# A change to a kernel

A Trainium2 kernel in raw Bass. Each change is traced through the code before it is run; then its result is given, and at the end why.

## The inputs

The reference program's inputs, by name, type and shape:

~~~text
L0_attn_X: float32 [8, 256, 256]
L0_attn_Wq: float32 [256, 256]
L0_attn_bq: float32 [256]
L0_attn_Wk: float32 [256, 256]
L0_attn_bk: float32 [256]
L0_attn_Wv: float32 [256, 256]
L0_attn_bv: float32 [256]
L0_attn_Wo: float32 [256, 256]
L0_attn_bo: float32 [256]
L0_ffn_gate_w: float32 [14, 256]
L0_ffn_cls_w: float32 [14, 256]
L0_ffn_extra_scale: float32 [14]
L0_ffn_extra_bias: float32 [14]
L0_ffn_wg: float32 [14, 176, 256]
L0_ffn_wu: float32 [14, 176, 256]
L0_ffn_wd: float32 [14, 256, 176]
L0_ffn_sg: float32 [352, 256]
L0_ffn_su: float32 [352, 256]
L0_ffn_sd: float32 [256, 352]
L0_c: float32 [8, 256]
L0_wmod: float32 [256, 1536]
~~~

## The kernel

This version passes the check below. Parts that the changes do not touch are left out, as marked.

~~~python
from contextlib import ExitStack
import concourse.bass as bass
import concourse.mybir as mybir
import numpy as np
F32, F32R, I32, U32 = mybir.dt.float32, mybir.dt.float32r, mybir.dt.int32, mybir.dt.uint32
ACT = mybir.ActivationFunctionType
ALU = mybir.AluOpType
AX = mybir.AxisListType
ds = bass.ds
P = 128
BATCH, SEQ, HID = 8, 256, 256
HEADS, HDIM = 16, 16
T = BATCH * SEQ
TILES = T // P
TPB = SEQ // P
KC = HID // P
EXPERTS, INTER, SHARED = 14, 176, 352
HALF = INTER // 2
HPAD = 96
BLOCKS = (2 * T + EXPERTS * (P - 1)) // P
SLOTS = BLOCKS * P
EARLY_SUMS = BATCH - 2
assert 4 * (EARLY_SUMS + 1) <= BLOCKS
CHUNK = 512
CT = CHUNK // P
CHUNKS = T // CHUNK
TABLE_PARTS = 4
PARTS = 3 * HDIM
STACK = PARTS + 2
ROWS_OF = 64
PAIRS = HEADS // 2
STACKS = 4
LEAD = 23
MOVED = 6 * 16
WARM_UP = 28
MOD_STEPS = (4, 6, 8)
FIRST = 18
GATHERS = 8
EPS = 1e-5
HEAD = 4
ROUTED = 6
SHARED_ROWS = [P, P, SHARED - 2 * P]
X_CHUNKS = ((0, 2), (2, 4), (4, 8), (8, 16))
X_CHUNK_OF = (0, 1, 2, 2, 3, 3, 3, 3)
def adaln_block(nc, x_d, bqk_d, wq_d, wk_d, wv_d, bv_d, wo_d, bo_d, route_d, escale_d, ebias_d,
                wgu_d, wd_d, sgu_d, sd_d, ct_d, wmod_d, out_d):
    mod_scr = nc.dram_tensor("mod_scr", (BATCH, 4 * HID), F32, kind="Internal").ap()
    h2_rows = nc.dram_tensor("h2_rows", (T, HID), F32, kind="Internal").ap()
    chosen = nc.dram_tensor("chosen", (1 + 2 * T + SLOTS, HID), F32, kind="Internal").ap()
    ctx = ExitStack()
    phase1, phase2 = ExitStack(), ExitStack()
    def sb(name, shape, dt=F32, where=None):
        return (where or ctx).enter_context(nc.sbuf_tensor(name, shape, dt))
    def flag(name):
        return ctx.enter_context(nc.semaphore(name))
    with ctx:
# ... lines 57 to 59 left out
        with nc.sbuf_tensor("at_pos", [P, 2 * TILES, P], F32R) as at_pos:
            with nc.sbuf_tensor("in_block", [P, 2 * TILES, BLOCKS + 1], F32R) as in_block:
                pass
        with nc.sbuf_tensor("gathered", [P, GATHERS, HID], F32) as gathered:
# ... lines 64 to 76 left out
        def sb1(name, shape, dt=F32):
            return sb(name, shape, dt, phase1)
        stacks = [sb1(f"{side}st{i}", [P, PAIRS, SEQ], F32R) for i in range(STACKS - 1) for side in "qk"]
        with nc.sbuf_tensor("wmod", [P, KC, 6 * HID], F32) as wmod:
# ... lines 81 to 104 left out
        OT = sb1("OT", [P, 4, SEQ])
# ... lines 106 to 112 left out
        def sb2(name, shape, dt=F32):
            return sb(name, shape, dt, phase2)
# ... lines 115 to 136 left out
        before = sb2("before", [P, EXPERTS + 1, EXPERTS])
# ... lines 138 to 159 left out
        bank = [ctx.enter_context(nc.psum_tensor(f"bank{i}", [P, 512], F32)) for i in range(8)]
        ST, SM, PV = bank[0:2], bank[2:4], bank[4]
        A, B, C = bank[5], bank[6], bank[7]
        MOD_ROWS = (A, C, C)
        GATE_UP, DOWN, COUNTS, TABLE = (bank[0:2], bank[4:6]), bank[6:8], bank[2], bank[3]
        ROWS, GU, PROD, OUT = bank[0:2], bank[2:4], bank[4:6], bank[6:8]
        def h2T(k, tokens):
            half = (h2Ta, h2Tb)[tokens.start // (T // 2)]
            return half[:, k, tokens.start % (T // 2):(tokens.stop - 1) % (T // 2) + 1]
# ... lines 169 to 193 left out
        psMax, max_done = flag("psMax"), flag("max_done")
# ... lines 195 to 222 left out
        LAST = BATCH - 1
        def after(eng, done, n):
            if n > 0:
                eng.wait_ge(done, n)
        def move_part(eng, stack, split, i, done):
            for e in range(2):
                row = ROWS_OF * e + i
                eng.dma_start(stack[row:row + 3 * HDIM - 2:3].bitcast(F32),
                              split[:, e, :].bitcast(F32)).then_inc(done, 16)
        def in_stack(eng, moved, b):
            eng.wait_ge(moved[b % STACKS], MOVED * (b // STACKS + 1))
        def split_free(eng, moved, b):
            if b >= 2:
                in_stack(eng, moved, 0 if b == 2 else b - 1)
        def split_of(b):
            return (other_hi, other_lo) if b == 1 else (qk_hi[:], qk_lo[:])
        def q_bank(b):
            return ST[0] if b == 1 else A
        def k_bank(b):
            return ST[1] if b == 1 else B
        def m_bank(b):
            return C if b == 0 else A
        def maxima_at(step):
            if step < LEAD - FIRST:
                return (FIRST + 2 * step, FIRST + 2 * step + 1)
            return (step + LEAD,) if step + LEAD < BATCH * HEADS else ()
        def gate_times_up(eng, j):
            c, m = j // 3, j % 3
            rows = SHARED_ROWS[m]
            eng.wait_ge(gu_evac, HEAD + 2 * (j + 1))
            if j > 0:
                eng.wait_ge(sg_mul, j)
            eng.tensor_tensor(sgT[c % 2][0:rows, m, :], sgT[c % 2][0:rows, m, :], sup[j % 2][0:rows, :], ALU.mult
                              ).then_inc(sg_mul, 1)
        def blocks(eng, body):
            for n in range(BLOCKS):
                batch = n // 4 - 1
                body(n, n % 4, BLOCKS - 1 - n, batch if 0 <= batch < EARLY_SUMS else None)
# ... lines 261 to 265 left out
            def load_x(q):
                first, last = X_CHUNKS[q]
                sp.dma_start(x[:, first:last, :], x_d[first * P:last * P, :].rearrange("(t p) d -> p t d", p=P)
                             ).then_inc(x_in[q], 16)
# ... lines 270 to 277 left out
            def move_queries(b):
                after(sp, psS, HEADS * (b - STACKS + 1))
                if b == STACKS - 1:
                    sp.wait_ge(ps_mod, 3)
                hi, lo = split_of(b)
                sp.wait_ge(q_hi, 2 * (b + 1))
                for i in (1, 2):
                    move_part(sp, qst[b % STACKS], hi[:, 0:2], i, moved_q[b % STACKS])
                sp.wait_ge(q_lo, 2 * (b + 1))
                move_part(sp, qst[b % STACKS], lo[:, 0:2], 0, moved_q[b % STACKS])
            def move_keys(b):
                after(sp, psS, HEADS * (b - STACKS + 1))
                sp.wait_ge(keys_set, min(b + 1, STACKS))
                hi, lo = split_of(b)
                sp.wait_ge(k_hi, 2 * (b + 1))
                for i in (0, 1):
                    move_part(sp, kst[b % STACKS], hi[:, 2:4], i, moved_k[b % STACKS])
                sp.wait_ge(k_lo, 2 * (b + 1))
                move_part(sp, kst[b % STACKS], lo[:, 2:4], 2, moved_k[b % STACKS])
            def place_maxima(b):
                for done, part in ((m_hi, 0), (m_lo, 1)):
                    sp.wait_ge(done, b + 1)
                    sp.dma_start(qst[b % STACKS][PARTS + part:ROWS_OF + PARTS + part + 1:ROWS_OF].bitcast(F32),
                                 mrow[:, part, :].bitcast(F32)).then_inc(mrow_in, 16)
            def load_rows(b):
                after(sp, x1_done, b - 1)
                sp.dma_start(mod3[:, b:b + 1].rearrange("p b m d -> p (b m d)"), mod_scr[b:b + 1, 0:3 * HID].to_broadcast(
                    (P, 3 * HID))).then_inc(modb_in[b % 2], 16)
                sp.dma_start(gates[:, b:b + 1].rearrange("p b d -> p (b d)"), mod_scr[b:b + 1, 3 * HID:4 * HID].to_broadcast(
                    (P, HID))).then_inc(modb_in[b % 2], 16)
            def store_h2(b):
                sp.wait_ge(h2_done, b + 1)
                sp.dma_start(h2_rows[b * SEQ:(b + 1) * SEQ, :].rearrange("(t p) d -> p t d", p=P),
                             h2[:, b * TPB:(b + 1) * TPB, :]).then_inc(h2_out, 16)
# ... lines 312 to 331 left out
                    move_keys(b + 3)
                if b + 1 < BATCH:
                    place_maxima(b + 1)
                if b == 0:
                    sp.dma_start(route_w[:], route_d.rearrange("(k p) n -> p k n", p=P)).then_inc(shared_w_in, 16)
                    for m, rows in enumerate(SHARED_ROWS):
                        sp.dma_start(sd[0:rows, m, :], sd_d[m * P:m * P + rows, :]).then_inc(shared_w_in, 16)
                    sp.wait_ge(modr_done, 3)
                    sp.dma_start(mod_scr, modr[:, 2 * HID:6 * HID]).then_inc(mod_stored, 16)
                    sp.wait_ge(mod_stored, 16)
            load_rows(LAST)
            store_h2(LAST - 2)
            sp.wait_ge(x1_done, BATCH)
            sp.dma_start(wgu[:, 0], wgu_d[0:P]).then_inc(ffn_w_in, 16)
            for b in range(LAST - 1, BATCH):
                store_h2(b)
            sp.dma_start(wgu[:, 1], wgu_d[P:2 * P]).then_inc(ffn_w_in, 16)
            sp.wait_ge(wd_pads_done, 1)
            for s in range(2):
                sp.dma_start(wd[0:HALF, s], wd_d[:, s * HALF:(s + 1) * HALF, :].rearrange("e p n -> p e n")).then_inc(ffn_w_in, 16)
            for r in range(4):
                sp.wait_ge(ob_out[r], 16 * ((BLOCKS - r + 3) // 4))
            n = TILES // 4
            for q in range(4):
                for choice in range(2):
                    at = 1 + choice * T + q * n * P
                    sp.dma_start(picked[:, choice, q * n:(q + 1) * n, :],
                                 chosen[at:at + n * P, :].rearrange("(t p) d -> p t d", p=P)).then_inc(picked_in[q], 16)
            for t in range(0, TILES, 2):
                sp.wait_ge(result_done, t + 2)
                sp.dma_start(out_d[t * P:(t + 2) * P, :].rearrange("(t p) d -> p t d", p=P), x[:, t:t + 2, :]
                             ).then_inc(stored_out, 16)
            sp.wait_ge(stored_out, 8 * TILES)
        @block.tensor
        def _(pe):
            def modulation_columns():
                for n in range(2 * KC):
                    for k in range(KC):
                        mm = pe.matmul(C[:, n * BATCH:(n + 1) * BATCH], wmod[:, k, n * P:(n + 1) * P], siluc[:, k, :],
                                       start=(k == 0), stop=(k == KC - 1))
                mm.then_inc(ps_cols, 1)
            def modulation_rows(n):
                for k in range(KC):
                    mm = pe.matmul(MOD_ROWS[n][0:BATCH, :], siluc[:, k, :], wmod[:, k, n * 512:n * 512 + 512],
                                   start=(k == 0), stop=(k == KC - 1))
                mm.then_inc(ps_mod, 1)
            def turn_tokens(b, out):
                pe.wait_ge(z1_done, (b + 1) * 2)
                for t in range(TPB):
                    for k in range(KC):
                        mm = pe.transpose(out[:, k * SEQ + t * P:k * SEQ + t * P + P], z1[:, t, k * P:k * P + P], ident[:])
                mm.then_inc(psT, 1)
            def project(b, w, out, c):
                for k in range(KC):
                    mm = pe.matmul(out[:, c * SEQ:(c + 1) * SEQ], w[:, k, c * P:c * P + P], hT[b % 2][:, k, :],
                                   start=(k == 0), stop=(k == KC - 1))
                return mm
            def project_q(b):
                pe.wait_ge(hT_done, (b + 1) * 2)
                if b == 2:
                    pe.wait_ge(q_lo, 2)
                if b >= 3:
                    pe.wait_ge(m_lo, b - 1)
                for c in range(2):
                    mm = project(b, wq, q_bank(b), c)
                mm.then_inc(psQ, 1)
            def project_k(b):
                pe.wait_ge(hT_done, (b + 1) * 2)
                if b == 2:
                    pe.wait_ge(k_lo, 2)
                for c in range(2):
                    mm = project(b, wk, k_bank(b), c)
                mm.then_inc(psK, 1)
            def project_v(b, out):
                for t in range(TPB):
                    for k in range(KC):
                        mm = pe.matmul(out[:, t * HID:(t + 1) * HID], hT[b % 2][:, k, t * P:t * P + P], wv[:, k, :],
                                       start=(k == 0), stop=(k == KC - 1))
                mm.then_inc(psV, 1)
            def max_half(b, h, qt):
                e, pair = h % 2, h // 2
                if qt == 0:
                    if h == 0:
                        in_stack(pe, moved_q, b)
                        in_stack(pe, moved_k, b)
                    after(pe, max_done, b * HEADS + h - 1)
                rows = slice(ROWS_OF * e, ROWS_OF * e + PARTS)
                mm = pe.matmul(SM[e][:, qt * SEQ:(qt + 1) * SEQ], qst[b % STACKS][rows, pair, qt * P:qt * P + P],
                               kst[b % STACKS][rows, pair, :], start=True, stop=True)
                if qt == TPB - 1:
                    mm.then_inc(psMax, 1)
            def max_unit(m):
                max_half(m // HEADS, m % HEADS, 0)
                max_half(m // HEADS, m % HEADS, 1)
            def turn_maxima(b):
                pe.wait_ge(max_done, (b + 1) * HEADS)
                for qt in range(TPB):
                    mm = pe.transpose(m_bank(b)[0:HEADS, qt * P:(qt + 1) * P], mx[b % 2][:, qt, :], ident[:])
                mm.then_inc(psM, 1)
            def score_half(b, h, kt):
                e, pair = h % 2, h // 2
                if kt == 0:
                    if h == 0:
                        pe.wait_ge(mrow_in, 32 * (b + 1))
                    after(pe, exp_done, b * HEADS + h - 1)
                rows = slice(ROWS_OF * e, ROWS_OF * e + STACK)
                mm = pe.matmul(ST[e][:, kt * SEQ:(kt + 1) * SEQ], kst[b % STACKS][rows, pair, kt * P:kt * P + P],
                               qst[b % STACKS][rows, pair, :], start=True, stop=True)
                if kt == TPB - 1:
                    mm.then_inc(psS, 1)
            def weigh(b, g):
                if g == 0:
                    pe.wait_ge(v_done, b + 1)
                if g % 2 == 0:
                    after(pe, pv_evac, 2 * b + g // 2)
                pe.wait_ge(exp_done, b * HEADS + 4 * g + 4)
                for kt in range(TPB):
                    for j in range(4):
                        mm = pe.matmul(PV[32 * j:32 * j + 32, (g % 2) * SEQ:(g % 2 + 1) * SEQ],
                                       vst[b % 3][:, kt, 4 * g + j, :], probs[:, (g % 2) * 4 + j, kt, :],
                                       start=(kt == 0), stop=(kt == TPB - 1))
                mm.then_inc(psPV, 1)
            def turn_output(b):
                pe.wait_ge(pv_evac, (b + 1) * 2)
                after(pe, wo_evac, b)
                pe.wait_ge(m_lo, min(b + 2, BATCH))
                pe.wait_ge(q_lo, 2 * min(b + 4, BATCH))
                pe.wait_ge(mod_raw, 3)
                for qt, out in enumerate((C, A)):
                    for g in range(4):
                        mm = pe.transpose(out[:, g * P:(g + 1) * P], OT[:, g, qt * P:qt * P + P], ident[:])
                    mm.then_inc(psOT, 1)
            def turn_back(b):
                pe.wait_ge(on_done, (b + 1) * 2)
                for t in range(TPB):
                    for k in range(KC):
                        mm = pe.transpose(C[:, k * SEQ + t * P:k * SEQ + t * P + P], On[:, t, k * P:k * P + P], ident[:])
                mm.then_inc(psOnT, 1)
            def project_out(b):
                pe.wait_ge(onT_evac, b + 1)
                for t in range(TPB):
                    for k in range(KC):
                        mm = pe.matmul(C[:, t * HID:(t + 1) * HID], OnT[:, k, t * P:t * P + P], wo[:, k, :],
                                       start=(k == 0), stop=(k == KC - 1))
                mm.then_inc(psWo, 1)
            def turn_second(b):
                pe.wait_ge(h2_done, b + 1)
                if b == 0:
                    pe.wait_ge(max_done, BATCH * HEADS)
                else:
                    pe.wait_ge(h2T_done, b)
                for k in range(KC):
                    for t in range(TPB):
                        mm = pe.transpose(SM[0][:, k * SEQ + t * P:k * SEQ + t * P + P], h2[:, b * TPB + t, k * P:k * P + P], ident[:])
                mm.then_inc(psT2, 1)
            def router(b):
                if b == 0:
                    pe.wait_ge(shared_w_in, 16 * 4)
                pe.wait_ge(h2T_done, b + 1)
                after(pe, r_evac, b)
                for t in range(TPB):
                    at = (b * TPB + t) * P
                    for k in range(KC):
                        mm = pe.matmul(SM[1][:, t * 2 * EXPERTS:(t + 1) * 2 * EXPERTS], h2T(k, slice(at, at + P)),
                                       route_w[:, k, :], start=(k == 0), stop=(k == KC - 1))
                mm.then_inc(ps_r, 1)
            pe.wait_ge(ident_done, 1)
            for _ in range(WARM_UP):
                pe.transpose(A[:, 0:P], ident[:], ident[:])
            pe.wait_ge(siluc_step, 3)
            pe.wait_ge(wmod_in, 16)
            modulation_columns()
            turn_tokens(0, B)
            pe.wait_ge(wq_scaled, 1)
            project_q(0)
            pe.wait_ge(wk_in, 16)
            project_k(0)
            pe.wait_ge(cols_done, 3)
            turn_tokens(1, C)
            pe.wait_ge(wv_in, 16)
            project_v(0, PV)
            project_q(1)
            project_k(1)
            turn_tokens(2, C)
            max_unit(0)
            max_unit(1)
            pe.wait_ge(hT_done, 6)
            project_v(1, C)
            for m in range(2, HEADS):
                max_unit(m)
            pe.wait_ge(v_done, 2)
            turn_maxima(0)
            project_q(2)
            for m in range(HEADS, FIRST):
                max_unit(m)
            project_k(2)
            pe.wait_ge(q_lo, 4)
            pe.wait_ge(k_lo, 4)
            for b in range(BATCH):
                for h in range(HEADS):
                    ahead_of = maxima_at(b * HEADS + h)
                    for kt in range(TPB):
                        for m in ahead_of[:1]:
                            max_half(m // HEADS, m % HEADS, kt)
                        score_half(b, h, kt)
                    for m in ahead_of[1:]:
                        max_unit(m)
                    if h == 0 and b + 3 < BATCH:
                        pe.wait_ge(k_lo, 6)
                        after(pe, v_done, b + 2 if b >= 1 else 0)
                        turn_tokens(b + 3, B)
                    if h == 0 and b >= 1:
                        weigh(b - 1, 3)
                    if h == 2 and b + 3 < BATCH:
                        project_k(b + 3)
                    if h == 4 and b >= 1:
                        turn_output(b - 1)
                    if h in MOD_STEPS and b == 0:
                        n = MOD_STEPS.index(h)
                        if n == 0:
                            pe.wait_ge(wmod_rows_in, 16)
                            pe.wait_ge(q_lo, 6)
                            pe.wait_ge(m_lo, 1)
                        if n == 2:
                            pe.wait_ge(mod_raw, 2)
                        modulation_rows(n)
                    if h == 6:
                        weigh(b, 0)
                    if h == 8 and b >= 1:
                        turn_back(b - 1)
                    if h == 9 and b + 2 < BATCH:
                        pe.wait_ge(k_lo, 2 * min(b + 4, BATCH))
                        project_v(b + 2, B)
                    if h == 10 and b + 1 < BATCH:
                        after(pe, on_done, 2 * b)
                        pe.wait_ge(mod_raw, 1)
                        turn_maxima(b + 1)
                    if h == 10:
                        weigh(b, 1)
                    if b >= 1 and h == (12 if b < LAST else 10):
                        if b == 1:
                            pe.wait_ge(wo_in, 16)
                        project_out(b - 1)
                    if h == 13:
                        weigh(b, 2)
                    if h == 14 and b + 3 < BATCH:
                        project_q(b + 3)
                    if b == LAST - 1:
                        if h in (12, 14):
                            turn_second(h // 2 - 6)
                        if h in (13, 15):
                            router(h // 2 - 6)
                    if b == LAST:
                        if h in (0, 3, 7, 12):
                            turn_second((0, 3, 7, 12).index(h) + 2)
                        if h in (2, 5, 9, 13):
                            router((2, 5, 9, 13).index(h) + 2)
            weigh(LAST, 3)
            def gate_up(j, sides=(0, 1)):
                c, m = j // 3, j % 3
                rows = SHARED_ROWS[m]
                pe.wait_ge(h2T_done, (c + 1) * CT // TPB)
                if sides == (1,):
                    pass
                elif j < 2:
                    pe.wait_ge((exp_done, pv_evac)[j], BATCH * (HEADS, 2)[j])
                    pe.wait_ge(on_done, 2 * (BATCH - 1 + j))
                else:
                    pe.wait_ge(gu_evac, HEAD + 2 * (j - 1))
                for side in sides:
                    at = side * SHARED + m * P
                    for k in range(KC):
                        mm = pe.matmul(GATE_UP[j % 2][side][0:rows, :], sgu[:, k, at:at + rows],
                                       h2T(k, slice(c * CHUNK, (c + 1) * CHUNK)), start=(k == 0), stop=(k == KC - 1))
                if 1 in sides:
                    mm.then_inc(ps_gu, 1)
            def down(c):
                pe.wait_ge(sg_mul, 3 * (c + 1))
                if c == 0:
                    pe.wait_ge(wo_evac, BATCH)
                for half in range(2):
                    pe.wait_ge(z_evac, HEAD + 2 * (c - 1) + half + 1)
                    for t in range(2):
                        tok = (2 * half + t) * P
                        for m, rows in enumerate(SHARED_ROWS):
                            mm = pe.matmul(DOWN[half][:, t * HID:(t + 1) * HID], sgT[c % 2][0:rows, m, tok:tok + P],
                                           sd[0:rows, m, :], start=(m == 0), stop=(m == 2))
                    mm.then_inc(ps_dn, 1)
            pe.wait_ge(sgu_in, 16)
            turn_output(LAST)
            gate_up(0, sides=(0,))
            turn_back(LAST)
            project_out(LAST)
            gate_up(0, sides=(1,))
            turn_second(ROUTED)
            router(ROUTED)
            gate_up(1)
            turn_second(LAST)
            router(LAST)
            for j in range(2, 6):
                gate_up(j)
            down(0)
            gate_up(6)
            pe.wait_ge(masks_done, 2)
            pe.wait_ge(tri_step, 3)
            pe.matmul(COUNTS[:, 0:(TILES + 1) * EXPERTS], tri[:], masks[:].rearrange("p t e -> p (t e)"), start=True, stop=False)
            for t in range(TILES):
                mm = pe.matmul(COUNTS[:, (t + 1) * EXPERTS:(TILES + 1) * EXPERTS], ones[:],
                               masks[:, t:t + 1, :].to_broadcast((P, TILES - t, EXPERTS)), start=False, stop=(t == TILES - 1))
            mm.then_inc(ps_cnt, 1)
            gate_up(7)
            gate_up(8)
            down(1)
            for j in range(9, 12):
                gate_up(j)
            for i in range(2 * TILES):
                if i % (2 * TILES // TABLE_PARTS) == 0:
                    pe.wait_ge(tables_done, 2 * (i * TABLE_PARTS // (2 * TILES) + 1))
                mm = pe.matmul(TABLE[:, 0:BLOCKS + 1], at_pos[:, i, :], in_block[:, i, :], start=(i == 0), stop=(i == 2 * TILES - 1))
            mm.then_inc(ps_table, 1)
            down(2)
            pe.wait_ge(z_evac, HEAD + 2 * (CHUNKS - 1))
            pe.wait_ge(ffn_w_in, 64)
            pe.wait_ge(pads_done, 2)
            pe.wait_ge(slots_known, 1)
            def turn_rows(n):
                u, r = n % 2, n % GATHERS
                pe.wait_ge(hb_in[r], 16 * (n // GATHERS + 1))
                pe.wait_ge(hbT_done, HEAD + n - 1)
                for k in range(KC):
                    mm = pe.transpose(ROWS[u][:, k * P:(k + 1) * P], hb[r][:, k * P:(k + 1) * P], ident[:])
                mm.then_inc(psRows, 1)
            def expert(n):
                return pe.value_load(eid[0:1, ds(n, 1)], min_val=0, max_val=EXPERTS - 1)
            def expand(n, u, e):
                pe.wait_ge(hbT_done, HEAD + n + 1)
                pe.wait_ge(hg_done, HEAD + n - 1)
                for k in range(KC):
                    mm = pe.matmul(GU[u][:, 0:2 * INTER], hbT[u][:, k, :],
                                   wgu[:, k, ds(e, 1), :].rearrange("p o n -> p (o n)"), start=(k == 0), stop=(k == KC - 1))
                mm.then_inc(psGU, 1)
            def turn_product(n, u):
                pe.wait_ge(hg_done, HEAD + n + 1)
                pe.wait_ge(hgT_done, HEAD + n - 1)
                for s in range(2):
                    mm = pe.transpose(PROD[u][0:HPAD, s * P:(s + 1) * P], hg[u][:, s, :], ident[:])
                mm.then_inc(psProd, 1)
            def contract(n, u, e):
                pe.wait_ge(hgT_done, HEAD + n + 1)
                pe.wait_ge(ob_done, HEAD + n - 1)
                for s in range(2):
                    mm = pe.matmul(OUT[u][:, 0:HID], hgT[u][:, s, :],
                                   wd[:, s, ds(e, 1), :].rearrange("p o n -> p (o n)"), start=(s == 0), stop=(s == 1))
                mm.then_inc(psOut, 1)
            turn_rows(0)
            turn_rows(1)
            expand(0, 0, expert(0))
            def body(n, r, left, batch):
                u = r % 2
                if left >= 1:
                    e = expert(n + 1)
                if left >= 2:
                    turn_rows(n + 2)
                turn_product(n, u)
                if left >= 1:
                    expand(n + 1, 1 - u, e)
                contract(n, u, expert(n))
            blocks(pe, body)
            pe.wait_ge(ob_done, HEAD + BLOCKS)
            down(3)
        @block.scalar
        def _(act):
            act.dma_start(x[:, 0:2, :], x_d[0:2 * P, :].rearrange("(t p) d -> p t d", p=P)).then_inc(x_in[0], 16)
            act.dma_start(bqk[:], bqk_d).then_inc(bqk_in, 16)
            act.dma_start(wv[:], wv_d.rearrange("(k p) n -> p k n", p=P)).then_inc(wv_in, 16)
            act.dma_start(wo[:], wo_d.rearrange("(k p) n -> p k n", p=P)).then_inc(wo_in, 16)
            act.wait_ge(ct_in, 16)
            act.activation(esc[:], ct[:], ACT.Exp, scale=-1.0).then_inc(esc_done, 1)
            act.wait_ge(wq_in, 16)
            act.activation(wq[:], wq[:], ACT.Copy, scale=HDIM ** -0.5).then_inc(wq_scaled, 1)
            act.wait_ge(cols_done, 3)
            def modulate(b, turned):
                act.wait_ge(psT, b + 1)
                after(act, psV, b - 1)
                for k in range(KC):
                    act.activation(hT[b % 2][:, k, :], turned[:, k * SEQ:(k + 1) * SEQ], ACT.Identity,
                                   bias=sa[:, k, b:b + 1], scale=ca1[:, k, b:b + 1]).then_inc(hT_done, 1)
            def keep_q_hi(b):
                split_free(act, moved_q, b)
                act.wait_ge(psQ, b + 1)
                for c in range(2):
                    act.activation(split_of(b)[0][:, c, :], q_bank(b)[:, c * SEQ:(c + 1) * SEQ], ACT.Identity,
                                   bias=bqk[:, c:c + 1]).then_inc(q_hi, 1)
            def keep_k_hi(b):
                split_free(act, moved_k, b)
                act.wait_ge(psK, b + 1)
                for c in range(2):
                    act.activation(split_of(b)[0][:, 2 + c, :], k_bank(b)[:, c * SEQ:(c + 1) * SEQ], ACT.Identity,
                                   bias=bqk[:, 2 + c:3 + c]).then_inc(k_hi, 1)
            def keep_m_hi(b):
                after(act, mrow_in, 32 * b)
                act.wait_ge(psM, b + 1)
                act.activation(mrow[:, 0, :], m_bank(b)[0:HEADS, 0:SEQ], ACT.Copy, scale=-1.0).then_inc(m_hi, 1)
            def exponential(b, h):
                g, j = h // 4, h % 4
                act.wait_ge(psS, b * HEADS + (h + 1))
                if j == 0:
                    after(act, psPV, b * 4 + (g - 1))
                act.activation(probs[:, (g % 2) * 4 + j], ST[h % 2][:], ACT.Exp).then_inc(exp_done, 1)
            def keep_weighed(b, half):
                act.wait_ge(psPV, b * 4 + (2 * half + 2))
                after(act, psOT, b * 2)
                act.activation(OT[:, 2 * half:2 * half + 2, :], PV[:], ACT.Copy).then_inc(pv_evac, 1)
            def keep_turned_output(b):
                act.wait_ge(psOnT, b + 1)
                after(act, psWo, b)
                act.activation(OnT[:], C[:], ACT.Copy).then_inc(onT_evac, 1)
            def keep_modulation_row(n):
                act.wait_ge(ps_mod, n + 1)
                act.activation(modr[:, n * 512:(n + 1) * 512], MOD_ROWS[n][0:BATCH, :], ACT.Copy).then_inc(mod_raw, 1)
# ... lines 752 to 781 left out
            def keep_gate_up(j):
                c, m = j // 3, j % 3
                rows = SHARED_ROWS[m]
                act.wait_ge(ps_gu, j + 1)
                if m == 0:
                    act.wait_ge(ps_dn, HEAD + 2 * (c - 1))
                act.activation(sgT[c % 2][0:rows, m, :], GATE_UP[j % 2][0][0:rows, :], ACT.Silu).then_inc(gu_evac, 1)
                if j >= 2:
                    act.wait_ge(sg_mul, j - 1)
                act.activation(sup[j % 2][0:rows, :], GATE_UP[j % 2][1][0:rows, :], ACT.Copy).then_inc(gu_evac, 1)
            def keep_down(c):
                for half in range(2):
                    act.wait_ge(ps_dn, HEAD + c * 2 + half + 1)
                    act.activation(zsh[:, c * CT + 2 * half:c * CT + 2 * half + 2, :], DOWN[half][:], ACT.Copy).then_inc(z_evac, 1)
# ... lines 796 to 813 left out
            def keep_rows(n, u):
                act.wait_ge(psRows, n + 1)
                act.wait_ge(psGU, HEAD + n - 1)
                act.activation(hbT[u][:], ROWS[u][:, 0:HID], ACT.Copy).then_inc(hbT_done, 1)
            keep_rows(0, 0)
            keep_rows(1, 1)
            def body(n, r, left, batch):
                u = r % 2
                act.wait_ge(psGU, HEAD + n + 1)
                act.wait_ge(hg_done, HEAD + n - 1)
                act.activation(bsil[u][:], GU[u][:, 0:INTER], ACT.Silu).then_inc(bsil_done, 1)
                if left >= 2:
                    keep_rows(n + 2, u)
# ... lines 827 to 832 left out
        def _(dve):
            for i in range(2):
                dve.memset(kst[i][:].bitcast(F32), 1.0).then_inc(keys_set, 1)
            def statistics(b):
                tiles = range(b * TPB, (b + 1) * TPB)
                dve.wait_ge(x_in[X_CHUNK_OF[b]], 16)
                for t in tiles:
                    dve.bn_stats(stats[:, t, :], x[:, t, :]).then_inc(stat_step, 1)
                dve.wait_ge(stat_step, 4 * b + 2)
                for t in tiles:
                    dve.bn_aggr(mv[:, t, :], stats[:, t, :]).then_inc(stat_step, 1)
# ... lines 844 to 851 left out
            def normalise(b):
                dve.wait_ge(rstd_done, b + 1)
                after(dve, psT, b)
                for t in range(TPB):
                    at = b * TPB + t
                    dve.tensor_scalar(z1[:, t, :], x[:, at, :], mv[:, at, 0:1], rstd[:, at:at + 1],
                                      ALU.subtract, ALU.mult).then_inc(z1_done, 1)
            def modulation_columns():
                dve.wait_ge(ps_cols, 1)
                dve.tensor_copy(sa[:].rearrange("p k b -> p (k b)"), C[:, 0:KC * BATCH]).then_inc(cols_done, 1)
                dve.tensor_scalar(ca1[:].rearrange("p k b -> p (k b)"), C[:, KC * BATCH:2 * KC * BATCH], 1.0, None,
                                  ALU.add).then_inc(cols_done, 1)
                dve.wait_ge(bqk_in, 16)
                dve.tensor_scalar(bqk[:, 0:2], bqk[:, 0:2], HDIM ** -0.5, None, ALU.mult).then_inc(cols_done, 1)
            def modulation_rows():
                dve.wait_ge(mod_raw, 3)
                for n, at in enumerate((2 * HID, 5 * HID)):
                    g = modr[:, at:at + HID]
                    dve.tensor_scalar(sgn[:, n, :], g, 0.0, 2.0, ALU.is_ge, ALU.mult).then_inc(floor_step, 1)
                    dve.tensor_scalar(minus[:, n, :], g, -1.0, 0.25, ALU.mult, ALU.max).then_inc(floor_step, 1)
                    dve.wait_ge(floor_step, 3 * n + 2)
                    dve.tensor_tensor(g, g, minus[:, n, :], ALU.max).then_inc(floor_step, 1)
                    dve.wait_ge(floor_step, 3 * n + 3)
                    dve.scalar_tensor_tensor(out=g, in0=sgn[:, n, :], scalar=-1.0, in1=g, op0=ALU.add, op1=ALU.mult
                                             ).then_inc(modr_done, 1)
                dve.tensor_scalar(modr[:, 4 * HID:5 * HID], modr[:, 4 * HID:5 * HID], 1.0, None, ALU.add).then_inc(modr_done, 1)
            def keep_q_lo(b):
                dve.wait_ge(q_hi, 2 * (b + 1))
                split_free(dve, moved_q, b)
                for c in range(2):
                    dve.scalar_tensor_tensor(out=split_of(b)[1][:, c, :], in0=q_bank(b)[:, c * SEQ:(c + 1) * SEQ], scalar=bqk[:, c:c + 1],
                                             in1=split_of(b)[0][:, c, :].bitcast(F32), op0=ALU.add, op1=ALU.subtract).then_inc(q_lo, 1)
            def keep_k_lo(b):
                dve.wait_ge(k_hi, 2 * (b + 1))
                split_free(dve, moved_k, b)
                for c in range(2):
                    dve.scalar_tensor_tensor(out=split_of(b)[1][:, 2 + c, :], in0=k_bank(b)[:, c * SEQ:(c + 1) * SEQ], scalar=bqk[:, 2 + c:3 + c],
                                             in1=split_of(b)[0][:, 2 + c, :].bitcast(F32), op0=ALU.add, op1=ALU.subtract).then_inc(k_lo, 1)
            def keep_v(b, out):
                dve.wait_ge(psV, b + 1)
                after(dve, psPV, 4 * (b - 2))
                dve.tensor_tensor(vst[b % 3][:, :, :, 0:HDIM], out[:].rearrange("p (t h d) -> p t h d", t=TPB, h=HEADS),
                                  bvb[:].rearrange("p (o h d) -> p o h d", o=1, h=HEADS).to_broadcast((P, TPB, HEADS, HDIM)),
                                  ALU.add).then_inc(v_done, 1)
            def max_unit(m):
                b, h = m // HEADS, m % HEADS
                e, pair = h % 2, h // 2
                if h == 0:
                    after(dve, psM, b - 1)
                dve.wait_ge(psMax, m + 1)
                at = PAIRS * e + pair
                dve.tensor_reduce(mx[b % 2][:, :, at], SM[e][:].rearrange("p (t k) -> p t k", t=TPB),
                                  AX.X, ALU.max).then_inc(max_done, 1)
            def keep_m_lo(b):
                dve.wait_ge(m_hi, b + 1)
                after(dve, mrow_in, 32 * b)
                dve.scalar_tensor_tensor(out=mrow[:, 1, :], in0=m_bank(b)[0:HEADS, 0:SEQ], scalar=-1.0, in1=mrow[:, 0, :].bitcast(F32),
                                         op0=ALU.mult, op1=ALU.subtract).then_inc(m_lo, 1)
            def statistics2(b):
                dve.wait_ge(x1_done, b + 1)
                first, last = b * TPB, (b + 1) * TPB
                for t in range(first, last):
                    dve.bn_stats(stats[:, t, :], x[:, t, :]).then_inc(stat2_step, 1)
                dve.wait_ge(stat2_step, first + last)
                for t in range(first, last):
                    dve.bn_aggr(mv[:, t, :], stats[:, t, :]).then_inc(stat2_step, 1)
            def normalise2(b):
                dve.wait_ge(rstd2_done, 2 * b + 2)
                for t in range(b * TPB, (b + 1) * TPB):
                    dve.tensor_scalar(h2[:, t, :], x[:, t, :], mv[:, t, 0:1], rstd[:, t:t + 1],
                                      ALU.subtract, ALU.mult).then_inc(z2_done, 1)
            def weighed_by_sum(b, qt):
                dve.wait_ge(psOT, b * 2 + (qt + 1))
                heads = (C, A)[qt][:].rearrange("p (h d) -> p h d", h=HEADS)
                dve.reciprocal(rs[:, qt, :], heads[:, :, HDIM]).then_inc(rs_done, 1)
                dve.wait_ge(rs_done, b * 2 + (qt + 1))
                if qt == 0:
                    after(dve, psOnT, b)
                dve.tensor_tensor(On[:, qt, :].rearrange("p (h d) -> p h d", h=HEADS), heads[:, :, 0:HDIM],
                                  rs[:, qt, :].rearrange("p (h o) -> p h o", o=1).to_broadcast((P, HEADS, HDIM)),
                                  ALU.mult).then_inc(on_done, 1)
            def keep_attention(b):
                dve.wait_ge(psWo, b + 1)
                after(dve, x1_done, b)
                dve.tensor_tensor(att[:], C[:].rearrange("p (t d) -> p t d", t=TPB),
                                  bob[:].rearrange("p (o d) -> p o d", o=1).to_broadcast((P, TPB, HID)), ALU.add
                                  ).then_inc(wo_evac, 1)
            def residual(b):
                dve.wait_ge(modb_in[b % 2], (b // 2 + 1) * 32)
                dve.wait_ge(wo_evac, b + 1)
                dve.tensor_tensor(att[:], att[:], mod3[:, b:b + 1, 0, :].to_broadcast((P, TPB, HID)), ALU.mult).then_inc(ga_done, 1)
                dve.wait_ge(ga_done, b + 1)
                tiles = x[:, b * TPB:(b + 1) * TPB, :]
                dve.tensor_tensor(tiles, att[:], tiles, ALU.add).then_inc(x1_done, 1)
            def modulate2(b):
                tiles = h2[:, b * TPB:(b + 1) * TPB, :]
                dve.wait_ge(z2_done, TPB * (b + 1))
                dve.wait_ge(h2_done, b)
                dve.tensor_tensor(tiles, tiles, mod3[:, b:b + 1, 2, :].to_broadcast((P, TPB, HID)), ALU.mult).then_inc(h2_step, 1)
                dve.wait_ge(h2_step, b + 1)
                dve.tensor_tensor(tiles, tiles, mod3[:, b:b + 1, 1, :].to_broadcast((P, TPB, HID)), ALU.add).then_inc(h2_done, 1)
            def keep_turned(b):
                dve.wait_ge(psT2, b + 1)
                dve.tensor_copy(h2T(slice(0, KC), slice(b * SEQ, (b + 1) * SEQ)), SM[0][:].rearrange("p (k t) -> p k t", k=KC)).then_inc(h2T_done, 1)
            def keep_logits(b):
                dve.wait_ge(ps_r, b + 1)
                dve.tensor_copy(lg[:, b * TPB:(b + 1) * TPB, :], SM[1][:, 0:TPB * 2 * EXPERTS].rearrange("p (t e) -> p t e", t=TPB)
                                ).then_inc(r_evac, 1)
# ... lines 960 to 973 left out
            statistics(3)
            max_unit(0)
            max_unit(1)
            keep_v(1, C)
            for m in range(2, HEADS):
                max_unit(m)
            keep_m_lo(0)
            max_unit(16)
            keep_q_lo(2)
            for m in range(HEADS + 1, FIRST):
                max_unit(m)
            keep_k_lo(2)
            for b in range(BATCH):
                for h in range(HEADS):
                    for m in maxima_at(b * HEADS + h):
                        max_unit(m)
                    if h == 0 and 1 <= b and b + 2 < BATCH:
                        keep_q_lo(b + 2)
# ... lines 992 to 1042 left out
            def step(ins):
                steps[0] += 1
                ins.then_inc(route_step, 1)
                dve.wait_ge(route_step, steps[0])
            def rows(v):
                return v[:].rearrange("p (t o) -> p t o", o=1).to_broadcast((P, TILES, EXPERTS))
            def cols(v):
                return v.rearrange("p (o e) -> p o e", o=1).to_broadcast((P, TILES, EXPERTS))
# ... lines 1051 to 1094 left out
            def of_slots(v, i, n):
                return v.rearrange("p c t -> p (c t)")[:, i:i + wide].rearrange("p (i o) -> p i o", o=1).to_broadcast((P, wide, n))
# ... lines 1097 to 1125 left out
            def product(n, u):
                dve.wait_ge(bsil_done, n + 1)
                dve.wait_ge(psProd, HEAD + n - 1)
                dve.tensor_tensor(hg[u][:, :, 0:HALF], bsil[u][:].rearrange("p (s n) -> p s n", s=2),
                                  GU[u][:, INTER:2 * INTER].rearrange("p (s n) -> p s n", s=2), ALU.mult
                                  ).then_inc(hg_done, 1)
            def gate_shared(b):
                z = zsh[:, ds(b * TPB, TPB), :]
                dve.tensor_tensor(z, z, gates[:, ds(b, 1), :].to_broadcast((P, TPB, HID)), ALU.mult).then_inc(sum_step, 1)
            def add_shared(b):
                tiles = x[:, ds(b * TPB, TPB), :]
                dve.wait_ge(sum_step, b * 2 + 1)
                dve.tensor_tensor(tiles, tiles, zsh[:, ds(b * TPB, TPB), :], ALU.add).then_inc(sum_step, 1)
# ... lines 1139 to 1155 left out
            def add(t):
                dve.wait_ge(gated, t + 1)
                dve.tensor_tensor(x[:, t, :], x[:, t, :], picked[:, 1, t, :], ALU.add).then_inc(result_done, 1)
# ... lines 1159 to 1177 left out
            def deviation(b):
                pool.wait_ge(stat_step, 4 * (b + 1))
                tiles = slice(b * TPB, (b + 1) * TPB)
                pool.tensor_scalar(rstd[:, tiles], mv[:, tiles, 1], EPS, None, ALU.add).then_inc(rstd_step, 1)
                pool.wait_ge(rstd_step, b + 1)
                pool.tensor_tensor(rstd[:, tiles], rstd[:, tiles], neghalf[:, tiles], ALU.pow).then_inc(rstd_done, 1)
            def normalise(b):
                pool.wait_ge(rstd_done, b + 1)
                pool.wait_ge(psT, b)
                for t in range(b * TPB, (b + 1) * TPB):
                    pool.tensor_scalar(z1[:, t % TPB, :], x[:, t, :], mv[:, t, 0:1], rstd[:, t:t + 1],
                                       ALU.subtract, ALU.mult).then_inc(z1_done, 1)
# ... lines 1190 to 1197 left out
            def residual(b):
                pool.wait_ge(modb_in[b % 2], (b // 2 + 1) * 32)
                pool.wait_ge(wo_evac, b + 1)
                pool.tensor_tensor(att[:], att[:], mod3[:, b:b + 1, 0, :].to_broadcast((P, TPB, HID)), ALU.mult
                                   ).then_inc(ga_done, 1)
                pool.wait_ge(ga_done, b + 1)
                tiles = x[:, b * TPB:(b + 1) * TPB, :]
                pool.tensor_tensor(tiles, att[:], tiles, ALU.add).then_inc(x1_done, 1)
            def deviation2(b):
                tiles = slice(b * TPB, (b + 1) * TPB)
                pool.wait_ge(stat2_step, 4 * (b + 1))
                pool.tensor_scalar(rstd[:, tiles], mv[:, tiles, 1], EPS, None, ALU.add).then_inc(rstd2_done, 1)
                pool.wait_ge(rstd2_done, 2 * b + 1)
                pool.tensor_tensor(rstd[:, tiles], rstd[:, tiles], neghalf[:, tiles], ALU.pow).then_inc(rstd2_done, 1)
            def normalise2(b):
                pool.wait_ge(rstd2_done, 2 * b + 2)
                for t in range(b * TPB, (b + 1) * TPB):
                    pool.tensor_scalar(h2[:, t, :], x[:, t, :], mv[:, t, 0:1], rstd[:, t:t + 1],
                                       ALU.subtract, ALU.mult).then_inc(z2_done, 1)
            def modulate2(b):
                tiles = h2[:, b * TPB:(b + 1) * TPB, :]
                pool.wait_ge(z2_done, TPB * (b + 1))
                pool.tensor_tensor(tiles, tiles, mod3[:, b:b + 1, 2, :].to_broadcast((P, TPB, HID)), ALU.mult
                                   ).then_inc(h2_step, 1)
                pool.wait_ge(h2_step, b + 1)
                pool.tensor_tensor(tiles, tiles, mod3[:, b:b + 1, 1, :].to_broadcast((P, TPB, HID)), ALU.add
                                   ).then_inc(h2_done, 1)
# ... lines 1225 to 1262 left out
            def gather(n):
                pool.indirect_dma_start(hb[n % GATHERS], None, h2_rows, bass.IndirectOffsetOnAxis(ap=tok[:, n:n + 1], axis=0)
                                        ).then_inc(hb_in[n % GATHERS], 16)
# ... lines 1266 to 1277 left out
def kernel(**inputs):
    import concourse.bacc as bacc
    from concourse.bass_utils import run_bass_kernel_spmd
    a = {n.replace("L0_", ""): np.asarray(v) for n, v in inputs.items()}
    arrays = host_layout(a)
    nc = bacc.Bacc("TRN2", target_bir_lowering=False, num_devices=1)
    args = [nc.dram_tensor(n, v.shape, mybir.dt.from_np(v.dtype), kind="ExternalInput").ap() for n, v in arrays.items()]
    out = nc.dram_tensor("out", (T, HID), F32, kind="ExternalOutput").ap()
    adaln_block(nc, *args, out)
    result = run_bass_kernel_spmd(nc, [arrays], core_ids=[0])
    return result.results[0]["out"].reshape(BATCH, SEQ, HID)
def host_layout(a):
    c = np.ascontiguousarray
    def by_rows(v):
        return c(v.reshape(-1, PAIRS, 2, HDIM).transpose(0, 2, 3, 1).reshape(v.shape))
# ... lines 1293 to 1306 left out
~~~

## The check

Each version is built for the chip and then run in the instruction-level simulator with its race detector on. The run must end, and the outputs must be finite and agree with the reference within bounds. A version can fail by a data race, a semaphore race, a deadlock, NaN or inf, wrong values, a read of memory that it has not written, or a refusal by the build. The simulator fills memory that was never written with NaN and refuses most reads of bytes that still belong to an earlier tile. The race detector takes semaphore waits and drains, with what follows from them, as order. Queue order serves between TensorE's matmuls and transposes, except in the row-tile case below; on another engine it does not order a compute instruction's write after an earlier compute instruction's read, whatever the distance. It also counts as data races, when nothing orders them, two engines on one PSUM bank and 32-partition quadrant, reads included; two matmuls from different row tiles of one tiling mode into one bank and quadrant; and two Pool instructions in which different Q7 cores both read or both write the same 16 partitions, the cores being counted from each operand's start partition. A wait on an engine's compute instruction covers its earlier compute instructions. Most reads of SBUF or PSUM bytes last written under another tensor's name are refused, padding included.

## Change 1, to the kernel above

~~~diff
--- before.py
+++ after.py
@@ -529,13 +529,15 @@
             pe.wait_ge(k_lo, 4)
             for b in range(BATCH):
                 for h in range(HEADS):
-                    ahead_of = maxima_at(b * HEADS + h)
-                    for kt in range(TPB):
-                        for m in ahead_of[:1]:
-                            max_half(m // HEADS, m % HEADS, kt)
-                        score_half(b, h, kt)
-                    for m in ahead_of[1:]:
-                        max_unit(m)
+                    if h % 2 == 0:
+                        ahead_of = maxima_at(b * HEADS + h) + maxima_at(b * HEADS + h + 1)
+                        for i in range(2):
+                            for kt in range(TPB):
+                                for m in ahead_of[i:i + 1]:
+                                    max_half(m // HEADS, m % HEADS, kt)
+                                score_half(b, h + i, kt)
+                        for m in ahead_of[2:]:
+                            max_unit(m)
                     if h == 0 and b + 3 < BATCH:
                         pe.wait_ge(k_lo, 6)
                         after(pe, v_done, b + 2 if b >= 1 else 0)
~~~

### Trace

1. There is one hunk, in the TensorE loop over `b` and `h`.
   - It replaces the per-`h` emission of maxima and scores. At even `h`, maxima of steps `h` and `h + 1` are gathered and the scores of both heads are emitted, with surplus maxima afterwards.
   - At odd `h` only the other conditional work remains.
   - It touches banks `ST` and `SM`, stacks `qst` and `kst`, and semaphores `psS`, `psMax`, `exp_done`, `max_done`, `mrow_in`, `moved_q` and `moved_k`. No buffer, shape or operand is new.

2. Is every score and maximum still emitted once, in order?
   - At b=0, h=0 `maxima_at(0) + maxima_at(1)` is (18, 19, 20, 21). Unit 18 goes with score 0, unit 19 with score 1, then 20 and 21 follow.
   - h=2 gives 22 to 25. h=4 gives (26, 27) + (28,). From h=6 on there are two units per pair: 29 and 30, and so on.
   - The middle trip b=2, h=8 (steps 40 and 41) gives 63 and 64.
   - The last maximum is 127 at step 104, which is b=6, h=8. Step 105 gives `()`, so `ahead_of[1:2]` is empty and score 9 is still emitted.
   - At b=7 there are no maxima and all scores remain.
   - `psS` and `psMax` therefore reach the same counts in the same unit order, so `wait_ge(psMax, m + 1)` and `wait_ge(psS, b * HEADS + (h + 1))` still name the right unit.

3. Can two scores in a row overwrite a bank still being read?
   - Score h+1 writes `ST[(h+1) % 2]`, last read by exponential h-1. Its own `after(pe, exp_done, b * HEADS + h - 1)`, with h+1 substituted, asks for b*16+h, that is exponentials through h-1. At b=0, score 9 asks for 9, which covers exponential 8's predecessor count exactly.
   - The wait count needs checking: with h=8, head 9 asks for 9-1=8, meaning exponentials 0 to 7. The previous user of `ST[1]` is head 7, so 8 is the right number and the "9" above was a slip.
   - Maxima are alike. Unit m asks `max_done` for m-1, covering units 0 to m-2, and m-2 used the same `SM[e]`.
   - The first scores into `ST` also follow `q_lo` 4 and `k_lo` 4 before the loop, which close the earlier use as `q_bank(1)` and `k_bank(1)`.

4. Do different row tiles meet in one bank? Head parity picks both the rows (`ROWS_OF * e`) and the bank (`ST[e]` or `SM[e]`). Each bank thus gets one row tile of this mode, in any interleaving. The PSUM page of the Trainium skill names the danger for row tiles sharing a bank and quadrant. `turn_second` enters `SM[0]` after `max_done` 128.

5. Does score h+1, now ahead of the extras of slot h, close a wait cycle through `exponential`?
   - At j=0 ScalarE waits `psPV` for b*4+g-1.
   - Exponential 4 needs 4b, so `weigh(b - 1, 3)`, emitted in slot 0. The first score needing exponential 4 is head 6, in slot 6.
   - Exponential 8 needs `weigh(b, 0)` from slot 6. Head 10 needs it, in slot 10.
   - Exponential 12 needs `weigh(b, 1)` from slot 10. Head 14 needs it, in slot 14.
   - Exponential 0 needs `weigh(b - 1, 2)` from slot 13 of the previous batch. Heads 0 and 1 need only the previous batch's exponentials.
   - Every weighing precedes the score that leans on it.
   - The ScalarE loop's extras are left out. A cycle there would need ScalarE to wait, before exponential h-1, for extras of slot h. No printed line shows that.

6. Does the earlier maximum of step h+1 close a cycle through VectorE?
   - Its printed loop runs `for m in maxima_at(b * HEADS + h): max_unit(m)` before the first printed extra of the step.
   - With one unit per step, the second unit in slot h needs the reduction of step h-1. That one was emitted on TensorE in slot h-2, and sits behind VectorE extras of steps up to h-2.
   - With two per step, unit 21 needs reductions through 19, in step 0. Unit 25 needs those through 23, in step 2. Unit 28 needs those through 26, the first of step 4. None needs extras of its own slot through the printed lines.
   - `keep_q_lo(b + 2)` at step 0 leans on `project_q` from slot 14 of the batch before.
   - The remaining extras are left out. Only one waiting on a TensorE slot two steps ahead would bind.

7. What of the stack waits, where the move is largest?
   - Unit 32 has head 0 of batch 2 and calls `in_stack` for `moved_q` and `moved_k`. It moves from slot 9 to slot 8 at b=0, ahead of `modulation_rows(2)`. Could those moves wait for `ps_mod` 3?
   - `move_queries` has that wait only under `if b == STACKS - 1`, batch 3. That call also needs `q_hi` 8, whose projection is in slot 14, so it cannot stand before batch 2's query moves in a passing kernel.
   - `move_keys(2)` asks `keys_set` 3 and `k_lo` 6. `k_lo` 6 is already awaited in slot 0, and `q_lo` 6 in slot 4.
   - `move_keys(3)` asks `keys_set` 4, whose memset is left out, as is part of the SP order. It is called as `move_keys(b + 3)`.
   - At b=2 unit 64 needs batch 4 moved after `psS` 16, long met. Slot 8 then passes only `turn_back(1)`, which feeds `project_out(1)` in slot 12. SP work hanging on that output already could not stand before unit 64 at slot 9.

8. Does `turn_maxima(b + 1)` still have its inputs? It waits `max_done` (b+2)*16. At b=0 that is 32 reductions, the last being unit 31, emitted in slot 8, with the turn in slot 10. VectorE's unit 32 waits `psM` 1, from before the loop. It does not wait for the turn of slot 10.

9. Did a wait on `psS` or `psMax` quietly cover extras that now come later?
   - `probs` reuse has `psPV`; `mx` reuse has `psM`; `hT` reuse has `psV`; `z1` reuse has `psT`; `OT` reuse has `psOT`. Banks A, B and C have `m_lo`, `q_lo`, `k_lo`, `v_done`, `mod_raw` and `on_done`.
   - Stack reuse waits `psS` for 16*(b-3), and the stack's readers are maxima and scores only. Each batch's maxima precede its last score, so the count still covers them.
   - No printed reader leans on the moved order.

10. Are the odd slots' extras harmed? `project_v` at h=9, `weigh(b, 2)` at h=13, and the routers at odd h follow the same scores as before or more. `weigh(b, 2)` asks `exp_done` b*16+12, met by heads 0 to 11. Heads 14 and 15 come afterwards in slot 14.

11. No fault follows from the printed lines. The riskiest access is unit 32 in slot 8 at b=0, closed by `in_stack` with the batch-3-only `ps_mod` wait. Next is score h+1, closed by its `exp_done` wait. The remaining risk is a deadlock through the left-out ScalarE, VectorE or SP loops, with an unseen hidden order far behind. The forecast is a pass.

Verdict before the run: it passes the check (chance of passing: 80 in 100).

### Result

The version passed the check. It also gave the right result on a Trainium2 chip.

## Why change 1 passed

A near version failed with a data race:

~~~text
PsumBankConflict: PSUM bank conflict (core 0): DVE READ(bank3) and the earlier PE WRITE(bank3) both use PSUM bank 3, partitions 0-31, and nothing orders them: the earlier instruction is PE instruction #128 and engine DVE is only synchronized with PE instructions through #125.
Prior Instruction I-509 :  PE Matmult out=[dt.float32@bank3_set+256:[[512, 128], [1, 256]]] in=[dt.float32r@kst1_set+131328:[[2048, 48], [1, 256]], dt.float32r@qst1_set+131456:[[2048, 48], [1, 128]]] start_tensor_calc=True stop_tensor_calc=True tile_size=(64, 128) tile_position=(64, 0)  update:S[psMax]++1
[cut]
~~~

From that version to this one:

~~~diff
--- before.py
+++ after.py
@@ -531,13 +531,12 @@
                 for h in range(HEADS):
                     if h % 2 == 0:
-                        for head in (h, h + 1):
-                            ahead_of = maxima_at(b * HEADS + head)
+                        ahead_of = maxima_at(b * HEADS + h) + maxima_at(b * HEADS + h + 1)
+                        for i in range(2):
                             for kt in range(TPB):
-                                for m in ahead_of[:1]:
+                                for m in ahead_of[i:i + 1]:
                                     max_half(m // HEADS, m % HEADS, kt)
-                                score_half(b, head, kt)
-                        for head in (h, h + 1):
-                            for m in maxima_at(b * HEADS + head)[1:]:
-                                max_unit(m)
+                                score_half(b, h + i, kt)
+                        for m in ahead_of[2:]:
+                            max_unit(m)
                     if h == 0 and b + 3 < BATCH:
                         pe.wait_ge(k_lo, 6)
~~~

The regrouping could most easily have broken the order of the maxima. VectorE learns that a maximum is ready only from a count, `dve.wait_ge(psMax, m + 1)`, so TensorE must finish maxima in ascending order. `ahead_of[i:i + 1]` followed by `ahead_of[2:]` issues 18, 19, 20, 21 in slot 0, and ascending order after that.

The near version took `ahead_of[:1]` for each head and left `[1:]` for later, so slot 0 issued 18, 20, 19, 21. `psMax` then reached 20 when unit 20 finished, and VectorE's reduction of unit 19 was released before unit 19's matmul. The message names that matmul: stack 1 is batch 1, offset 131328 is row 64 plus 256, so pair 1, and row tile 64 is an odd head. That is head 3 of batch 1, unit 19, in `SM[1]`, bank 3. The gap from #125 to #128 fits: after unit 20's second half come a score half and the two halves of unit 19.

The counting rule comes from the code. That two engines on one bank and quadrant need an order comes from the message and the Trainium skill's PSUM page. Slot reuse is kept by the `max_done` and `exp_done` waits inside the halves.

The trace in hindsight. Step 2 decided it: it lists 18, 19, 20, 21 and concludes that `wait_ge(psMax, m + 1)` still names the right unit, which is exactly what the near version lost.

Step 3 is false at "score 9 asks for 9": `b * HEADS + h - 1` gives 8. The same step corrects it.

Step 6 is too narrow at "Only one waiting on a TensorE slot two steps ahead would bind". With two units per step, unit 25 in slot 2 needs the reduction of unit 23 in step 2, so a VectorE extra of step 1 waiting on slot 2's extras, one step ahead, would bind too.

Steps 5, 6 and 7 rested partly on left-out ScalarE, VectorE and SP lines. The passing run settles their deadlock doubts for this program in the simulator, and the correct result on Trainium2 shows that the run there ended.

To carry over. When matmuls signalled through one counting semaphore are regrouped, write out the new issue order and check that the n-th increment still belongs to the unit whose consumer waits for n.
